# A change to a kernel

A Trainium2 kernel in raw Bass. Each change is traced through the code before it is run; then its result is given, and at the end why.

## The inputs

From the reference program:

~~~python
kernel_name = 'mk_cond_resid_d2_seqx_r8_54c99b'
~~~

The reference program's inputs, by name, type and shape:

~~~text
x: float32 [64, 32, 512]
itok_B_8_3872: int32 [64]
itok_B_2_6: int32 [64]
L0_cond_log_dt: float32 [32]
L0_cond_C: float32 [32, 64, 2]
L0_cond_log_A_real: float32 [32, 64]
L0_cond_A_imag: float32 [32, 64]
L0_cond_D: float32 [32]
L1_cond_W_gate: float32 [1376, 512]
L1_cond_W_up: float32 [1376, 512]
L1_cond_W_down: float32 [512, 1376]
L1_cond_A_gate: float32 [1, 16, 16, 512]
L1_cond_B_gate: float32 [1, 16, 1376, 16]
L1_cond_A_up: float32 [1, 16, 16, 512]
L1_cond_B_up: float32 [1, 16, 1376, 16]
L1_cond_A_down: float32 [1, 16, 16, 1376]
L1_cond_B_down: float32 [1, 16, 512, 16]
~~~

## The kernel

This version passes the check below. Parts that the changes do not touch are left out, as marked.

~~~python
from contextlib import ExitStack
import concourse.bass as bass
from concourse import mybir
F32 = mybir.dt.float32
F32R = mybir.dt.float32r
I32 = mybir.dt.int32
ALU = mybir.AluOpType
ACT = mybir.ActivationFunctionType
P = 128
NB, NH, NL = 64, 32, 512
KB = NL // P
NM = 64
NF = 1376
FB = -(-NF // P)
Q = 32
FLAST = NF - (FB - 1) * P
R = 16
BT = 4
NT = NB // BT
LR = BT * R
CH = [(0, 512), (512, 512), (1024, NF - 1024)]
NC = len(CH)
BLK = [(0, 4), (4, 4), (8, 3)]
WG = 2 * NF
AW = KB * 2 * R
DW = FB * R
DA_W = 288
DB_W = NL - DA_W
RC = 4
PAIRS = NH // 2
PA, PB = 32, 16
HG = 8
NG = NH // HG
LOG2E, LN2_HI = 1.4426950408889634, 0.693359375
LN2_LO = 0.6931471805599453 - LN2_HI
PI = 3.141592653589793
PI_HI = 3.140625
PI_LO = PI - PI_HI
MAGIC = 12582912.0
ABS_BITS = 0x7FFFFFFF
# ... lines 41 to 44 left out
def program(nc, xT, xr, wgu, wd, atab, dtab, btab, bdtab, prm, lens, idx, out):
    top = ExitStack()
    with top:
        def sem(name):
            return top.enter_context(nc.semaphore(name))
        def sb(scope, name, shape, dt=F32):
            return scope.enter_context(nc.sbuf_tensor(name, shape, dt))
        xrow = nc.dram_tensor("xrow", (2 * P, NL), F32, kind="Internal")
        hrow = nc.dram_tensor("hrow", (FB * P, P), F32, kind="Internal")
        kpad = nc.dram_tensor("kpad", (NH, P + NL), F32, kind="Internal")
        w_hi = sb(top, "w_hi", [P, KB, WG], F32R)
        with ExitStack() as landing:
            w_raw = sb(landing, "w_raw", [P, KB, WG])
        w_lo = sb(top, "w_lo", [P, KB, WG], F32R)
        x = sb(top, "x", [P, NH, KB, NB])
        ident = sb(top, "ident", [P, P])
        amask = sb(top, "amask", [P, BT])
        amask_w = sb(top, "amask_w", [LR, NH, BT])
        amask_t = sb(top, "amask_t", [P, LR])
        idx_sb = sb(top, "idx_sb", [1, NB], I32)
        with ExitStack() as pk:
            th = sb(pk, "th", [P, 2, HG, PA + PB])
            rr = sb(pk, "rr", [P, 2, HG, PA + PB])
            ab = sb(pk, "ab", [P, 2, HG, PA + PB])
            e1 = sb(pk, "e1", [P, 2, HG, PA + PB])
            e2 = sb(pk, "e2", [P, 2, HG, PA])
            gg = sb(pk, "gg", [P, NG, HG, PA + PB])
            small = sb(pk, "small", [P, 37, NH])
            lvec = sb(pk, "lvec", [P, PA + PB])
# ... lines 74 to 80 left out
        a_gu = sb(top, "a_gu", [P, KB * 2, BT, R])
        a_raw = sb(top, "a_raw", [P, BT, AW])
        ad_raw = sb(top, "ad_raw", [P, BT, DW])
# ... lines 84 to 93 left out
        x_hi = sb(top, "x_hi", [P, KB, P], F32R)
        x_lo = sb(top, "x_lo", [P, KB, P], F32R)
        with ExitStack() as pa:
            with ExitStack() as pz:
                zeros = sb(pz, "zeros", [NH, P])
            toep = sb(pa, "toep", [P, RC, 2, NL])
            um = sb(pa, "um", [P, RC, 2 * KB * NB])
            lmask = sb(pa, "lmask", [P, KB, NB], I32)
            k_sb = sb(pa, "k_sb", [PA, NG, HG, PB])
# ... lines 103 to 108 stand in the diff
        h_raw = [sb(top, f"h_raw{i}", [P, 4, P]) for i in range(2)]
        t_m = sb(top, "t_m", [P, NH, BT])
        t_hi = sb(top, "t_hi", [P, P], F32R)
        t_lo = sb(top, "t_lo", [P, P], F32R)
# ... lines 113 to 119 left out
        ps_da = top.enter_context(nc.psum_tensor("ps_da", [P, 512], F32))
        ps_db = top.enter_context(nc.psum_tensor("ps_db", [P, 512], F32))
        ps_x = [top.enter_context(nc.psum_tensor(f"ps_x{i}", [P, 512], F32)) for i in range(2)]
# ... lines 123 to 127 left out
        prm_in, len_in, idx_in = sem("prm_in"), sem("len_in"), sem("idx_in")
        x_in = [sem(f"x_in{g}") for g in range(NG)]
        consts, ident_s, amask_ok, amaskw_ok, amask_ps, amaskt_ok = (
            sem("consts"), sem("ident_s"), sem("amask_ok"), sem("amaskw_ok"), sem("amask_ps"), sem("amaskt_ok"))
# ... lines 132 to 142 stand in the diff
        a_in = sem("a_in")
        ag_ok = sem("ag_ok")
        b_in, d_in = sem("b_in"), sem("d_in")
        bd_in = sem("bd_in")
        b_hi, b_lo = sem("b_hi"), sem("b_lo")
        bd_hi, bd_lo = sem("bd_hi"), sem("bd_lo")
        ad_hi, ad_lo = sem("ad_hi"), sem("ad_lo")
        xt_ok, xhi_ok, xlo_ok = sem("xt_ok"), sem("xhi_ok"), sem("xlo_ok")
        a_ps, tm_ok, thi_ok, tlo_ok = sem("a_ps"), sem("tm_ok"), sem("thi_ok"), sem("tlo_ok")
        g_ps, u_ps, silu_ok, act_ok = sem("g_ps"), sem("u_ps"), sem("silu_ok"), sem("act_ok")
# ... lines 153 to 158 stand in the diff
                                                   sem("tdlo_ok"))
        y_ps, y_ok, y_out = sem("y_ps"), sem("y_ok"), sem("y_out")
        def wait(eng, s, v):
            if not isinstance(v, int) or v > 0:
# ... lines 163 to 172 left out
        for c in range(NC):
            for kb in range(KB):
# ... lines 175 to 183 left out
        w_in = [sem(f"w_in{n}") for n in range(len(pieces))]
        w_top, w_rem_pool, w_rem_dve = sem("w_top"), sem("w_rem_pool"), sem("w_rem_dve")
        DT, NAR, DAR, DAI = 8, 9, 10, 11
        def taps_rows(g):
            return bass.AP(tensor=kpad, offset=g * HG * (P + NL) + P, ap=[[PB, PA], [P + NL, HG], [1, PB]])
        def shifted_taps(pair):
            return bass.AP(tensor=kpad, offset=pair * (2 * (P + NL)) + 1, ap=[[1, P], [P + NL, 2], [1, NL]])
        block = top.enter_context(nc.Block())
        @block.sync
        def _(sp):
# ... lines 194 to 199 left out
                             xT[:, h0 * w:(h0 + nh) * w]).then_inc(x_in[g], 16)
            def store_taps(g):
                sp.wait_ge(k_ready, g + 1)
                sp.dma_start(taps_rows(g), k_sb[:, g, :, :]).then_inc(k_out[g], 16)
# ... lines 204 to 210 stand in the diff
                sp.dma_start(um[:, slot, :], xr[bass.ds(pair * P, P), :]).then_inc(um_in[slot], 16)
            def indices(a, q):
                return [sp.value_load(idx_sb[0:1, bass.ds((2 * a + q) * BT + b, 1)], min_val=0, max_val=15)
                        for b in range(BT)]
            def load_a(t, ids):
                wait(sp, ag_ok, t)
                for b in range(BT):
                    src = atab[bass.ds(ids[b], 1), :, :].rearrange("a p n -> (a p) n")
                    sp.dma_start(a_raw[:, b, :], src).then_inc(a_in, 16)
            def load_ad(t, ids):
                wait(sp, ad_lo, t)
                for b in range(BT):
                    src = dtab[bass.ds(ids[b], 1), :, :].rearrange("a p n -> (a p) n")
                    sp.dma_start(ad_raw[:, b, :], src).then_inc(d_in, 16)
# ... lines 225 to 229 left out
            for pair in range(RC):
                load_um(pair, pair, True)
            load_x(0, 0)
            load_x(0, 1)
            for n in range(2 * KB):
                load_piece(n)
# ... lines 236 to 242 stand in the diff
                    load_x(1, pair)
            load_x(2, 0)
            store_taps(1)
            load_x(2, 1)
            for pair in range(RC, 2 * RC):
                load_um(pair, pair - RC, False)
                load_toep(pair, pair - RC, 1)
                if pair >= RC + 2:
                    store_taps(pair - RC)
                    load_x(3, pair - RC - 2)
            def load_b(t, ids):
                wait(sp, u_ps, NC * t)
                for up in range(2):
                    for b in range(BT):
                        src = btab[bass.ds(ids[b], 1), up * R:(up + 1) * R, :].rearrange("a r n -> (a r) n")
                        sp.dma_start(b_raw[up * LR + b * R:up * LR + (b + 1) * R, :], src).then_inc(b_in, 16)
            def load_bd(t, ids):
                wait(sp, bd_lo, t)
                for b in range(BT):
                    src = bdtab[bass.ds(ids[b], 1), :, :].rearrange("a r n -> (a r) n")
                    sp.dma_start(bd_raw[b * R:(b + 1) * R, :], src).then_inc(bd_in, 16)
            def store_x(t, slot):
                sp.wait_ge(xsq_ok, t + 1)
                for part in range(P // Q):
                    src = x_sq[part * Q:(part + 1) * Q, :].rearrange("q (k j p) -> q k j p", p=Q, k=KB)
                    into = bass.AP(tensor=xrow, offset=slot * P * NL + part * Q,
                                   ap=[[NL, Q], [P, KB], [Q * NL, P // Q], [1, Q]])
                    sp.dma_start(into, src).then_inc(xrow_out, 16)
            def load_y(t, slot, into):
                wait(sp, y_out, 16 * t)
                sp.dma_start(into, xrow.ap()[slot * P:(slot + 1) * P, :]).then_inc(y_in, 16)
# ... lines 274 to 289 left out
            def store_h(t, c):
                col, w = CH[c]
                sp.wait_ge(hsq_ok, NC * t + c + 1)
                for part in range(P // Q):
                    rows = x_sq if c == 1 else h_sq
                    src = rows[part * Q:(part + 1) * Q, 0:w].rearrange("q (f t) -> q f t", t=Q)
                    into = bass.AP(tensor=hrow, offset=col * P + part * Q, ap=[[P, Q], [Q * P, w // Q], [1, Q]])
                    sp.dma_start(into, src).then_inc(h_out[c], 16)
            def load_h(t, c):
# ... lines 299 to 301 left out
                src = bass.AP(tensor=hrow, offset=f0 * P * P, ap=[[P, P], [P * P, full], [1, P]])
                sp.dma_start(h_raw[c % 2][:, 0:full, :], src).then_inc(h_in[c], 16)
# ... lines 304 to 307 left out
            def body(a, q, k, last):
# ... lines 309 to 325 left out
                if last:
                    sp.wait_ge(htlo_ok, (NC + 1) * t)
# ... lines 328 to 341 left out
        def _(pool):
            nc.gpsimd.memset(zeros[:, :], 0.0).then_inc(consts, 1)
            nc.gpsimd.iota(lvec[:, 0:PA], pattern=[[PB, PA]], base=0, channel_multiplier=0,
                           allow_small_or_imprecise_dtypes=True).then_inc(consts, 1)
            nc.gpsimd.iota(lvec[:, PA:PA + PB], pattern=[[1, PB]], base=0, channel_multiplier=0,
                           allow_small_or_imprecise_dtypes=True).then_inc(consts, 1)
# ... lines 348 to 353 stand in the diff
                                    pattern=[[-1, P]], channel_multiplier=1).then_inc(ident_s, 1)
            nc.gpsimd.memset(amask[:, :], SCALE).then_inc(amask_ok, 1)
            pool.wait_ge(amask_ok, 1)
            for h in range(2):
                v = amask[h * LR:(h + 1) * LR, :]
                nc.gpsimd.affine_select(out=v, in_=v, compare_op=ALU.is_ge, fill=0.0, base=0,
                                        pattern=[[-R, BT]], channel_multiplier=1).then_inc(amask_ok, 1)
            pool.wait_ge(amask_ok, 3)
            for h in range(2):
                v = amask[h * LR:(h + 1) * LR, :]
                nc.gpsimd.affine_select(out=v, in_=v, compare_op=ALU.is_ge, fill=0.0, base=R - 1,
                                        pattern=[[R, BT]], channel_multiplier=-1).then_inc(amask_ok, 1)
            def rem_part(n):
                pool.wait_ge(w_top, n + 1)
                nc.gpsimd.tensor_tensor(pieces[n][3], pieces[n][1], pieces[n][2].bitcast(F32),
# ... lines 369 to 375 stand in the diff
            pool.wait_ge(a_in, 16 * BT)
            pack_a(0)
            def body(a, q, k, last):
                if not last:
                    t = 2 * a + q + 1
# ... lines 381 to 391 stand in the diff
        def _(act):
            def top_part(n):
                act.wait_ge(w_in[n], 16)
                nc.scalar.copy(pieces[n][2], pieces[n][1]).then_inc(w_top, 1)
            def magnitudes(g):
                for h in range(g * HG, (g + 1) * HG):
                    ins = nc.scalar.activation(gg[:, g, h - g * HG, :], lvec[:, :], ACT.Exp, scale=small[:, DAR, h:h + 1])
                ins.then_inc(mag_done, 1)
            def trig(g):
# ... lines 401 to 404 left out
                nc.scalar.activation(e1[0:NM, s, :, :], ab[0:NM, s, :, :], ACT.Sin, bias=half_pi[0:NM, :],
                                     scale=-1.0).then_inc(trig_done, 1)
                nc.scalar.activation(e1[NM:P, s, :, :], rr[NM:P, s, :, :], ACT.Sin).then_inc(trig_done, 1)
                nc.scalar.activation(e2[0:NM, s, :, :], rr[0:NM, s, :, 0:PA], ACT.Sin).then_inc(trig_done, 1)
                nc.scalar.activation(e2[NM:P, s, :, :], ab[NM:P, s, :, 0:PA], ACT.Sin, bias=half_pi[NM:P, :],
                                     scale=-1.0).then_inc(trig_done, 1)
            act.wait_ge(amask_ok, 5)
            nc.scalar.copy(amask_w[:, :, :], amask[0:LR, :].unsqueeze(1).broadcast_to([LR, NH, BT])).then_inc(amaskw_ok, 1)
            act.wait_ge(consts, 5)
            act.wait_ge(dar_ok, 1)
            magnitudes(0)
            act.wait_ge(ang_in, 1)
            nc.scalar.activation(small[:, 16, :], small[:, 14, :], ACT.Sin).then_inc(ang_out, 1)
# ... lines 418 to 425 stand in the diff
            trig(2)
            for n in range(2, 4):
                top_part(n)
            trig(3)
            for n in range(4, 2 * KB):
# ... lines 431 to 437 stand in the diff
                wait(act, u_ps, NC * t)
                nc.scalar.copy(b_top[:, :], b_raw[:, :]).then_inc(b_hi, 1)
            def ht_hi_part(t, c):
                f0, nf = BLK[c]
                raw, full = h_raw[c % 2], nf if c < NC - 1 else nf - 1
                act.wait_ge(h_in[c], 16 * (1 + nf - full) * (t + 1))
                wait(act, down_ps, NC * (t - 1) + c + 1)
# ... lines 445 to 447 left out
            def turned_hi_part(c):
                f0, nf = BLK[c]
                ps, full = ps_turn[c], nf if c < NC - 1 else nf - 1
                act.wait_ge(ht_ps, c + 1)
                nc.scalar.copy(ht_hi[:, f0:f0 + full, :],
                               ps[:, 0:full * P].rearrange("p (f t) -> p f t", t=P)).then_inc(hthi_ok, 1)
                if full < nf:
                    nc.scalar.copy(ht_hi[0:FLAST, f0 + full, :], ps[0:FLAST, full * P:nf * P]).then_inc(hthi_ok, 1)
            def ad_hi_part(t):
                act.wait_ge(d_in, 16 * BT * (t + 1))
                wait(act, down_ps, NC * t)
                nc.scalar.copy(wd_hi[:, :, NL:NL + LR].rearrange("p f (b r) -> p f b r", r=R),
                               ad_raw[:, :, :].rearrange("p b (f r) -> p f b r", r=R)).then_inc(ad_hi, 1)
            def bd_hi_part(t):
                act.wait_ge(bd_in, 16 * BT * (t + 1))
                wait(act, y_ps, t)
                nc.scalar.copy(bd_spl[0:LR, :], bd_raw[:, :]).then_inc(bd_hi, 1)
            def body(a, q, k, last):
                t = 2 * a + q
                def silu(c):
                    n = NC * t + c
                    act.wait_ge(g_ps, n + 1)
# ... lines 470 to 515 left out
            nc.scalar.copy(x_hi[:, :, 0:(NH - 4) * BT], xt[:, :, 0:(NH - 4) * BT]).then_inc(x0_hi, 1)
            act.wait_ge(xt_ok, 2)
            nc.scalar.copy(x_hi[:, :, (NH - 4) * BT:P], xt[:, :, (NH - 4) * BT:P]).then_inc(xhi_ok, 1)
            act.wait_ge(k_ready, NG)
# ... lines 520 to 525 left out
            td_hi_part(NT - 1)
        @block.vector
        def _(dve):
            count = [0]
# ... lines 530 to 539 stand in the diff
                return small[:, i:i + n, :]
            V = nc.vector
            def exp_parts(src, at, n, beside=None):
                def step(ins, i):
                    chain(ins, True, beside, i)
                q_, s_, r_, k_ = sm(at, n), sm(at + n, n), sm(at + 2 * n, n), sm(at + 3 * n, n)
                step(V.tensor_scalar(r_, src, 88.0, -87.0, ALU.min, ALU.max), 0)
                step(V.tensor_scalar(s_, r_, LOG2E, MAGIC + 127.0, ALU.mult, ALU.add), 1)
                step(V.tensor_scalar(k_, s_, MAGIC + 127.0, None, ALU.subtract), 2)
                step(V.tensor_scalar(s_.bitcast(I32), s_.bitcast(I32), 23, None, ALU.logical_shift_left), 3)
                step(V.scalar_tensor_tensor(out=r_, in0=k_, scalar=-LN2_HI, in1=r_, op0=ALU.mult, op1=ALU.add), 4)
                step(V.scalar_tensor_tensor(out=r_, in0=k_, scalar=-LN2_LO, in1=r_, op0=ALU.mult, op1=ALU.add), 5)
                step(V.tensor_scalar(q_, r_, 1 / 5040, None, ALU.mult), 6)
# ... lines 553 to 558 stand in the diff
            step(V.memset(sgn[NM:P, :], -1.0), False)
            prm_ = lambda i, n=1: prm_sb[:, i:i + n, :]
            dve.wait_ge(prm_in, 16)
            AI2, C1AI, C0AI, N2, WR, WI, U = 22, 23, 24, 25, 26, 27, 28
            def mode_step(i):
                C0, C1, AI = prm_(3), prm_(4), prm_(2)
                ops = (lambda: V.tensor_tensor(sm(AI2), AI, AI, ALU.mult),
# ... lines 566 to 580 stand in the diff
                       lambda: V.tensor_tensor(sm(WI), sm(WI), sm(N2), ALU.mult),
                       lambda: V.tensor_scalar(sm(U), sm(WR), sgn[:, :], 2.0, ALU.mult, ALU.mult),
                       lambda: V.tensor_scalar(sm(U + 1), sm(WI), sgn[:, :], -2.0, ALU.mult, ALU.mult),
# ... lines 584 to 590 stand in the diff
                                   op1=ALU.mult).then_inc(dar_ok, 1)
            step(V.tensor_tensor(sm(DAI), prm_(2), sm(DT), ALU.mult))
            dve.wait_ge(consts, 5)
            def phase_step(g, i):
                s = g % 2
                hs = slice(g * HG, (g + 1) * HG)
                shape = [P, HG, PA + PB]
                t_, r_, a_ = th[:, s], rr[:, s], ab[:, s]
                if i > 0:
                    dve.wait_ge(phase_done, 5 * g + i)
                if i == 0:
                    ins = V.tensor_tensor(r_, small[:, DAI, hs].unsqueeze(2).broadcast_to(shape),
                                          lvec[:, :].unsqueeze(1).broadcast_to(shape), ALU.mult)
                elif i == 1:
                    ins = V.tensor_scalar(t_, r_, 1 / PI, MAGIC, ALU.mult, ALU.add)
                elif i == 2:
                    ins = V.tensor_scalar(a_, t_, MAGIC, None, ALU.subtract)
                elif i == 3:
                    ins = V.scalar_tensor_tensor(out=r_, in0=a_, scalar=-PI_HI, in1=r_, op0=ALU.mult, op1=ALU.add)
                elif i == 4:
                    ins = V.scalar_tensor_tensor(out=r_, in0=a_, scalar=-PI_LO, in1=r_, op0=ALU.mult, op1=ALU.add)
                else:
                    ins = V.tensor_scalar(a_.bitcast(I32), r_.bitcast(I32), ABS_BITS, None, ALU.bitwise_and)
                ins.then_inc(phase_done if i < 5 else trig_in, 1)
            def phases(g, first=0):
                for i in range(first, 6):
                    phase_step(g, i)
            def length_mask_step(i):
                if i == 0:
                    dve.wait_ge(len_in, 16)
                    V.tensor_copy(len_f[:, :], len_i[:, :]).then_inc(mask_done, 1)
                elif i <= KB:
                    if i == 1:
# ... lines 624 to 652 stand in the diff
            products = sm(PROD, 4).rearrange("p (g c) h -> p g c h", g=2)
            step(V.tensor_tensor(sm(25, 2), products[:, :, 0, :], products[:, :, 1, :], ALU.add))
            def taps(g):
                dve.wait_ge(k_ps, g + 1)
                step(V.tensor_copy(k_sb[:, g, :, :], ps_k[g % 2][0:PA, 0:HG * PB].rearrange("a (h b) -> a h b", b=PB)))
                V.scalar_tensor_tensor(out=k_sb[0:1, g, :, 0], in0=k_sb[0:1, g, :, 0], scalar=1.0,
                                       in1=prm_sb[0:1, 5, g * HG:(g + 1) * HG], op0=ALU.add,
                                       op1=ALU.add).then_inc(k_ready, 1)
            def tables(g):
                s = g % 2
                hs = slice(g * HG, (g + 1) * HG)
# ... lines 664 to 669 stand in the diff
                dve.wait_ge(trig_done, 4 * g + 4)
                w_ = ab[:, s, :, 0:PA]
                step(V.tensor_tensor(w_, c1[:, :, 0:PA], pr, ALU.mult), False)
                step(V.tensor_tensor(c2, c2, pi_, ALU.mult))
                step(V.tensor_tensor(c2, c2, w_, ALU.add))
                V.tensor_tensor(c2, c2, g_[:, :, 0:PA], ALU.mult).then_inc(tab_ready, 1)
                V.tensor_tensor(c1[:, :, PA:], c1[:, :, PA:], g_[:, :, PA:], ALU.mult).then_inc(tab_ready, 1)
            def add_conv(pair):
                dve.wait_ge(conv_ps, pair + 1)
                dve.wait_ge(x_in[2 * pair // HG], 32)
                V.copy_predicated(x[:, 2 * pair:2 * pair + 2, :, :].rearrange("p h k b -> p h (k b)"),
                                  lmask[:, :, :].rearrange("p k b -> p (k b)").unsqueeze(1).broadcast_to([P, 2, KB * NB]),
                                  ps_c[pair % RC][:, :].rearrange("p (h n) -> p h n", h=2)).then_inc(x1_ok, 1)
# ... lines 683 to 689 left out
            def rem_part(n):
                dve.wait_ge(w_top, n + 1)
                V.tensor_tensor(pieces[n][3], pieces[n][1], pieces[n][2].bitcast(F32),
                                ALU.subtract).then_inc(w_rem_dve, 1)
# ... lines 694 to 717 left out
            def x_lo_part(t):
                dve.wait_ge(xhi_ok, t + 1)
                V.tensor_tensor(x_lo[:, :, :], xt[:, :, :], x_hi[:, :, :].bitcast(F32),
                                ALU.subtract).then_inc(xlo_ok, 1)
# ... lines 722 to 725 left out
            def b_lo_part(t):
                dve.wait_ge(b_hi, t + 1)
                V.tensor_tensor(b_rem[:, :], b_raw[:, :], b_top[:, :].bitcast(F32), ALU.subtract).then_inc(b_lo, 1)
            def ad_lo_part(t):
                dve.wait_ge(ad_hi, t + 1)
                cols = lambda w: w[:, :, NL:NL + LR].rearrange("p f (b r) -> p f b r", r=R)
                V.tensor_tensor(cols(wd_lo), ad_raw[:, :, :].rearrange("p b (f r) -> p f b r", r=R),
                                cols(wd_hi).bitcast(F32), ALU.subtract).then_inc(ad_lo, 1)
            def bd_lo_part(t):
                dve.wait_ge(bd_hi, t + 1)
                V.tensor_tensor(bd_spl[LR:P, :], bd_raw[:, :], bd_spl[0:LR, :].bitcast(F32),
                                ALU.subtract).then_inc(bd_lo, 1)
# ... lines 738 to 740 left out
            def finish(t, y, da, db):
# ... lines 742 to 746 left out
                V.tensor_tensor(y[:, 0:DA_W], y[:, 0:DA_W], da[:, 0:DA_W], ALU.add).then_inc(y_ok, 1)
                V.tensor_tensor(y[:, DA_W:NL], y[:, DA_W:NL], db[:, 0:DB_W], ALU.add).then_inc(y_ok, 1)
            def ht_lo_part(t, c, turned=False):
# ... lines 750 to 752 left out
                dve.wait_ge(hthi_ok, (NC + 1) * t + c + 1 + (c == NC - 1))
                V.tensor_tensor(ht_lo[:, f0:f0 + full, :], raw[:, 0:full, :], ht_hi[:, f0:f0 + full, :].bitcast(F32),
                                ALU.subtract).then_inc(htlo_ok, 1)
                if full < nf:
                    V.tensor_tensor(ht_lo[0:FLAST, f0 + full, :], raw[0:FLAST, full, :],
                                    ht_hi[0:FLAST, f0 + full, :].bitcast(F32), ALU.subtract).then_inc(htlo_ok, 1)
# ... lines 759 to 764 left out
            def body(a, q, k, last):
# ... lines 766 to 794 left out
                V.tensor_tensor(t_m[:, :, :], ps_x[1][:, 0:P].rearrange("p (h b) -> p h b", b=BT),
                                amask[:, :].unsqueeze(1).broadcast_to([P, NH, BT]), ALU.mult).then_inc(tm_ok, 1)
                dve.wait_ge(thi_ok, t + 1)
                V.tensor_tensor(t_lo[:, :], t_m[:, :, :].rearrange("p h b -> p (h b)"), t_hi[:, :].bitcast(F32),
                                ALU.subtract).then_inc(tlo_ok, 1)
# ... lines 800 to 803 left out
                if k > 0:
                    bd_lo_part(t - 1)
                    ht_lo_part(t - 1, 2)
                if k == 0:
# ... lines 808 to 819 stand in the diff
                if not last:
                    square_x(t + 1)
                if k > 0:
                    td_m_part(t - 1, ps_db)
                if k > 0 and not last:
# ... lines 825 to 827 left out
            def first_x_lo(h0, h1):
                cols = slice(h0 * BT, h1 * BT)
                return V.tensor_tensor(x_lo[:, :, cols], xt[:, :, cols], x_hi[:, :, cols].bitcast(F32),
                                       ALU.subtract)
# ... lines 832 to 836 left out
            select_conv(PAIRS - 1, 0, BT).then_inc(x0_sel, 1)
# ... lines 838 to 840 left out
            select_conv(PAIRS - 1, BT, NB).then_inc(x1_ok, 1)
# ... lines 842 to 853 left out
        def _(pe):
            T = nc.tensor
            def taps(g):
                s = g % 2
                pe.wait_ge(tab_ready, 2 * g + 2)
                if g >= 2:
                    pe.wait_ge(k_ready, g - 1)
                for h in range(HG):
                    last = T.matmul(ps_k[s][0:PA, h * PB:(h + 1) * PB], e2[:, s, h, :], e1[:, s, h, PA:PA + PB],
                                    start=True, stop=True)
# ... lines 864 to 874 stand in the diff
                                        v, start=(d == 0), stop=(d == KB - 1))
                last.then_inc(conv_ps, 1)
            pe.wait_ge(amaskw_ok, 1)
            pe.wait_ge(ident_s, 2)
            T.transpose(ps_x[1][:, 0:LR], amask_w[:, :, :].rearrange("p h b -> p (h b)"),
# ... lines 880 to 888 left out
            for pair in range(RC, PAIRS):
                conv(pair)
            def lora_a(t):
                pe.wait_ge(ag_ok, t + 1)
# ... lines 893 to 895 left out
                else:
                    pe.wait_ge(act_ok, NC * t)
                for kb in range(KB):
                    w = a_gu[:, 2 * kb:2 * kb + 2, :, :].rearrange("p g b r -> p (g b r)")
                    ins = T.matmul(ps_x[1][:, 0:P], w, xt[:, kb, :], start=(kb == 0), stop=(kb == KB - 1))
                ins.then_inc(a_ps, 1)
            def down(f, bank, into):
                rows = P if f < FB - 1 else FLAST
                ps, c0, c1 = ((into[0], 0, DA_W), (into[1], DA_W, NL + LR))[bank]
                for hs, ws in ((ht_hi, wd_hi), (ht_hi, wd_lo), (ht_lo, wd_hi)):
                    ins = T.matmul(ps[:, 0:c1 - c0], hs[0:rows, f, :], ws[0:rows, f, c0:c1],
# ... lines 907 to 909 left out
            def down_chunk(t, c):
                pe.wait_ge(htlo_ok, (NC + 1) * t + c + 1 + (c == NC - 1))
                if c < NC - 1:
                    for f in range(BLK[c][0], BLK[c][0] + BLK[c][1]):
                        for bank in range(2):
                            ins = down(f, bank, (ps_da, ps_db))
                else:
                    for f in range(BLK[c][0], FB):
                        ins = down(f, 1, (ps_da, ps_db))
                    ins.then_inc(ad_ps, 1)
                    for f in range(BLK[c][0], FB):
                        ins = down(f, 0, (ps_da, ps_db))
                ins.then_inc(down_ps, 1)
            def transpose_td(t):
                pe.wait_ge(td_ok, t + 1)
                T.transpose(ps_x[0][:, 0:P], td_m[:, :, :].rearrange("p a r -> p (a r)"), ident[:, :]).then_inc(td_ps, 1)
            def down_lora(t, into):
                pe.wait_ge(tdlo_ok, t + 1)
                pe.wait_ge(bd_lo, t + 1)
                for ts, end in ((td_hi, False), (td_lo, True)):
                    T.matmul(into[0][:, 0:DA_W], ts[:, :], bd_spl[:, 0:DA_W], start=False, stop=end)
                    ins = T.matmul(into[1][:, 0:DB_W], ts[:, :], bd_spl[:, DA_W:NL], start=False, stop=end,
                                   skip_group_check=True)
                ins.then_inc(y_ps, 1)
            def lora_b(t, c):
# ... lines 935 to 939 left out
                gate.then_inc(g_ps, 1)
                up.then_inc(u_ps, 1)
            def transpose_act(t, c):
                f0, nf = BLK[c]
                pe.wait_ge(act_ok, NC * t + c + 1)
                for f in range(nf):
                    rows = P if f0 + f < FB - 1 else FLAST
                    ins = T.transpose(ps_turn[c][0:rows, f * P:(f + 1) * P], h_act[:, f * P:f * P + rows], ident[:, :])
                ins.then_inc(ht_ps, 1)
            def body(a, q, k, last):
                t = 2 * a + q
                def base(c, up):
                    w = CH[c][1]
                    ps = (ps_up if up else ps_gate)[c]
                    col = chunk_col(c, up)
                    if k == 0 and not up:
                        pe.wait_ge(w_rem_pool, (c + 1) * KB)
                    if c == 0 and not up:
                        if k == 0:
                            pe.wait_ge(x0_lo, 1)
                        pe.wait_ge(xlo_ok, t + 1)
                    if k > 0 and not up:
                        pe.wait_ge(act_ok, NC * (t - 1) + c + 1)
                    if c == 2 and up:
# ... lines 964 to 971 stand in the diff
                base(0, 1)
                base(1, 0)
                if k > 1:
                    down_lora(t - 2, (ps_da, ps_db))
# ... lines 976 to 982 stand in the diff
                    lora_b(t, c)
                if k > 0:
                    pe.wait_ge(w_rem_dve, len(pieces) - NP_POOL)
# ... lines 986 to 988 left out
                    for c in range(NC):
                        down_chunk(t - 1, c)
                        if last:
# ... lines 992 to 994 left out
            pe.wait_ge(htlo_ok, (NC + 1) * end + 1)
# ... lines 996 to 998 left out
            pe.wait_ge(htlo_ok, (NC + 1) * end + 2)
# ... lines 1000 to 1005 left out
            pe.wait_ge(htlo_ok, (NC + 1) * NT)
            for f in range(8, FB):
                ins = down(f, 1, z)
            ins.then_inc(ad_ps, 1)
            for f in range(8, FB):
                ins = down(f, 0, z)
            ins.then_inc(down_ps, 1)
            transpose_td(end)
            down_lora(end, z)
def kernel(x, itok_B_8_3872, itok_B_2_6, L0_cond_log_dt, L0_cond_C, L0_cond_log_A_real, L0_cond_A_imag, L0_cond_D,
# ... lines 1016 to 1032 left out
    a_gu = np.stack([a_g, a_u], axis=1).transpose(0, 4, 3, 1, 2).reshape(n_ad, P, KB * 2 * R)
# ... lines 1034 to 1047 left out
    ins = [nc.dram_tensor(k, v.shape, mybir.dt.from_np(v.dtype), kind="ExternalInput").ap() for k, v in arrays.items()]
# ... lines 1049 to 1053 left out
~~~

## The check

Each version is built for the chip and then run in the instruction-level simulator with its race detector on. The run must end, and the outputs must be finite and agree with the reference within bounds. A version can fail by a data race, a semaphore race, a deadlock, NaN or inf, wrong values, a read of memory that it has not written, or a refusal by the build. The simulator fills memory that was never written with NaN and refuses most reads of bytes that still belong to an earlier tile.

## Change 1, to the kernel above

~~~diff
--- before.py
+++ after.py
@@ -103,6 +103,7 @@
         bd_spl = sb(top, "bd_spl", [P, NL], F32R)
         h_act = sb(top, "h_act", [P, 512])
         spare = sb(top, "spare", [P, 1])
+        zero = sb(top, "zero", [P, 1])
         y_sb = sb(top, "y_sb", [P, NL])
         h_sq = sb(top, "h_sq", [P, 512])
         x_sq = sb(top, "x_sq", [P, NL])
@@ -132,11 +133,13 @@
         dar_ok = sem("dar_ok")
         phase_done, mask_done = sem("phase_done"), sem("mask_done")
         steps = sem("steps")
+        scaled = sem("scaled")
         mag_done, trig_in, trig_done = sem("mag_done"), sem("trig_in"), sem("trig_done")
         ang_in, ang_out, tab_ready = sem("ang_in"), sem("ang_out"), sem("tab_ready")
         k_ps, k_ready, zero_out = sem("k_ps"), sem("k_ready"), sem("zero_out")
         k_out = [sem(f"k_out{g}") for g in range(NG)]
         toep_in = [sem(f"toep_in{i}") for i in range(RC)]
+        toep_half = sem("toep_half")
         um_in = [sem(f"um_in{i}") for i in range(RC)]
         conv_ps, x1_ok = sem("conv_ps"), sem("x1_ok")
         x0_hi, x0_lo, x0_sel = sem("x0_hi"), sem("x0_lo"), sem("x0_sel")
@@ -153,6 +156,8 @@
         hsq_ok, ht_ps, hthi_ok, htlo_ok = sem("hsq_ok"), sem("ht_ps"), sem("hthi_ok"), sem("htlo_ok")
         h_in = [sem(f"h_in{c}") for c in range(NC)]
         h_out = [sem(f"h_out{c}") for c in range(NC)]
+        base_ps = sem("base_ps")
+        zero_ok = sem("zero_ok")
         ad_ps = sem("ad_ps")
         xsq_ok, xrow_out, y_in, y_last = sem("xsq_ok"), sem("xrow_out"), sem("y_in"), sem("y_last")
         down_ps, td_ok, td_ps, tdhi_ok, tdlo_ok = (sem("down_ps"), sem("td_ok"), sem("td_ps"), sem("tdhi_ok"),
@@ -204,7 +209,12 @@
             def load_toep(pair, slot, group):
                 sp.wait_ge(k_out[group], 16)
                 wait(sp, conv_ps, pair - RC + 1)
-                sp.dma_start(toep[:, slot, :, :], shifted_taps(pair)).then_inc(toep_in[slot], 16)
+                if pair == 0:
+                    for h in range(2):
+                        sp.dma_start(toep[:, slot, h, :], shifted_taps(pair)[:, h, :]).then_inc(
+                            toep_half if h == 0 else toep_in[slot], 16)
+                else:
+                    sp.dma_start(toep[:, slot, :, :], shifted_taps(pair)).then_inc(toep_in[slot], 16)
             def load_um(pair, slot, first):
                 if not first:
                     sp.wait_ge(conv_ps, pair - RC + 1)
@@ -236,7 +246,6 @@
             sp.wait_ge(idx_in, 16)
             ids0 = indices(0, 0)
             sp.wait_ge(zero_out, 16)
-            store_taps(0)
             for pair in range(RC):
                 load_toep(pair, pair, 0)
                 if pair < 2:
@@ -348,6 +357,7 @@
             nc.gpsimd.iota(lcol[:, :], pattern=[[P, KB]], base=0, channel_multiplier=1,
                            allow_small_or_imprecise_dtypes=True).then_inc(consts, 1)
             nc.gpsimd.memset(half_pi[:, :], PI / 2).then_inc(consts, 1)
+            nc.gpsimd.memset(zero[:, :], 0.0).then_inc(zero_ok, 1)
             nc.gpsimd.memset(ident[:, :], 0.0).then_inc(ident_s, 1)
             pool.wait_ge(ident_s, 1)
             nc.gpsimd.affine_select(out=ident[:, :], in_=ident[:, :], compare_op=ALU.not_equal, fill=1.0, base=0,
@@ -369,7 +379,9 @@
                                         ALU.subtract).then_inc(w_rem_pool, 1)
             def pack_a(t):
                 src = a_raw[:, :, :].rearrange("p b (k r) -> p k b r", r=R)
-                nc.gpsimd.tensor_copy(a_gu[:, :, :, :], src).then_inc(ag_ok, 1)
+                none = zero[:, :].unsqueeze(2).unsqueeze(3).broadcast_to([P, KB * 2, BT, R])
+                nc.gpsimd.tensor_tensor(a_gu[:, :, :, :], src, none, ALU.subtract).then_inc(ag_ok, 1)
+            pool.wait_ge(zero_ok, 1)
             pool.wait_ge(k_ready, NG)
             for n in range(NP_POOL):
                 rem_part(n)
@@ -381,11 +393,11 @@
                     pool.wait_ge(xsq_ok, t)
                     pool.wait_ge(xlo_ok, t)
                     pool.wait_ge(a_ps, t)
-                    pool.wait_ge(a_in, 16 * BT * (t + 1))
                     pool.wait_ge(x1_ok, PAIRS)
                     nc.gpsimd.tensor_copy(xt[:, :, :].rearrange("p k (h b) -> p k h b", b=BT),
                                           x[:, :, :, bass.ds(t * BT, BT)].rearrange("p h k b -> p k h b")
                                           ).then_inc(xt_ok, 1)
+                    pool.wait_ge(a_in, 16 * BT * (t + 1))
                     pack_a(t)
             tiles(pool, body)
         @block.scalar
@@ -418,8 +430,11 @@
             nc.scalar.activation(small[:, 17, :], small[:, 15, :], ACT.Sin, bias=half_pi[:, :],
                                  scale=-1.0).then_inc(ang_out, 1)
             trig(0)
-            for g in range(1, NG):
-                magnitudes(g)
+            magnitudes(1)
+            magnitudes(2)
+            act.wait_ge(k_ready, 1)
+            act.dma_start(taps_rows(0), k_sb[:, 0, :, :]).then_inc(k_out[0], 16)
+            magnitudes(3)
             trig(1)
             for n in range(0, 2):
                 top_part(n)
@@ -431,7 +446,7 @@
                 top_part(n)
             def x_hi_part(t):
                 act.wait_ge(xt_ok, t + 2)
-                act.wait_ge(g_ps, NC * (t - 1) + 1)
+                act.wait_ge(base_ps, t)
                 nc.scalar.copy(x_hi[:, :, :], xt[:, :, :]).then_inc(xhi_ok, 1)
             def b_hi_part(t):
                 act.wait_ge(b_in, 16 * 2 * BT * (t + 1))
@@ -530,10 +545,18 @@
             def chain(ins, now, beside=None, i=0):
                 count[0] += 1
                 ins.then_inc(steps, 1)
+                mine = count[0]
                 if beside is not None:
                     beside(i)
                 if now:
-                    dve.wait_ge(steps, count[0])
+                    dve.wait_ge(steps, mine)
+            def behind(done, back):
+                if len(done) >= back:
+                    dve.wait_ge(steps, done[-back])
+            def side(ins, done):
+                count[0] += 1
+                ins.then_inc(steps, 1)
+                done.append(count[0])
             def step(ins, now=True):
                 chain(ins, now)
             def sm(i, n=1):
@@ -553,6 +576,7 @@
                 for i, c in enumerate((1 / 720, 1 / 120, 1 / 24, 1 / 6, 1 / 2, 1.0), 7):
                     step(V.scalar_tensor_tensor(out=q_, in0=q_, scalar=c, in1=r_, op0=ALU.add, op1=ALU.mult), i)
                 return q_, s_
+            half_done, residue_done = [], []
             def stt(o, i, i0, s, i1, op0, op1):
                 step(V.scalar_tensor_tensor(out=sm(o), in0=sm(i0), scalar=s, in1=i1, op0=op0, op1=op1))
             step(V.memset(sgn[0:NM, :], 1.0), False)
@@ -566,15 +590,15 @@
                        lambda: V.tensor_tensor(sm(C1AI), C1, AI, ALU.mult),
                        lambda: V.tensor_tensor(sm(C0AI), C0, AI, ALU.mult))
                 if i < len(ops):
-                    step(ops[i](), False)
+                    side(ops[i](), residue_done)
             def residue_step(i):
                 C0, C1 = prm_(3), prm_(4)
                 ops = (lambda: V.tensor_tensor(sm(N2), sm(NAR), sm(NAR), ALU.mult),
+                       lambda: V.tensor_tensor(sm(WR), C0, sm(NAR), ALU.mult),
                        lambda: V.tensor_tensor(sm(N2), sm(N2), sm(AI2), ALU.add),
+                       lambda: V.tensor_tensor(sm(WI), C1, sm(NAR), ALU.mult),
                        lambda: V.reciprocal(sm(N2), sm(N2)),
-                       lambda: V.tensor_tensor(sm(WR), C0, sm(NAR), ALU.mult),
                        lambda: V.tensor_tensor(sm(WR), sm(C1AI), sm(WR), ALU.subtract),
-                       lambda: V.tensor_tensor(sm(WI), C1, sm(NAR), ALU.mult),
                        lambda: V.scalar_tensor_tensor(out=sm(WI), in0=sm(WI), scalar=-1.0, in1=sm(C0AI), op0=ALU.mult,
                                                       op1=ALU.subtract),
                        lambda: V.tensor_tensor(sm(WR), sm(WR), sm(N2), ALU.mult),
@@ -584,7 +608,8 @@
                        lambda: V.tensor_scalar(sm(U + 2), sm(WI), -2.0, None, ALU.mult),
                        lambda: V.tensor_scalar(sm(U + 3), sm(WR), -2.0, None, ALU.mult))
                 if i < len(ops):
-                    step(ops[i](), False)
+                    behind(residue_done, 2)
+                    side(ops[i](), residue_done)
             q_, s_ = exp_parts(prm_(0, 2), 0, 2, mode_step)
             step(V.scalar_tensor_tensor(out=sm(8, 2), in0=q_, scalar=1.0, in1=s_, op0=ALU.add, op1=ALU.mult))
             V.scalar_tensor_tensor(out=sm(DAR), in0=sm(NAR), scalar=-1.0, in1=sm(DT), op0=ALU.mult,
@@ -624,29 +649,55 @@
                         dve.wait_ge(mask_done, 1)
                     V.tensor_scalar(lmask[:, i - 1, :], len_f[:, :], lcol[:, i - 1:i], None,
                                     ALU.is_gt).then_inc(mask_done, 1)
-            beside = lambda i: phase_step(0, i)
-            chain(V.tensor_scalar(sm(12), sm(DAI), 0.5, None, ALU.mult), True, beside, 0)
-            chain(V.tensor_scalar(sm(13), sm(12), 1 / PI, MAGIC, ALU.mult, ALU.add), True, beside, 1)
-            chain(V.tensor_scalar(sm(13), sm(13), MAGIC, None, ALU.subtract), True, beside, 2)
-            chain(V.scalar_tensor_tensor(out=sm(14), in0=sm(13), scalar=-PI_HI, in1=sm(12), op0=ALU.mult, op1=ALU.add),
-                  True, beside, 3)
-            chain(V.scalar_tensor_tensor(out=sm(14), in0=sm(13), scalar=-PI_LO, in1=sm(14), op0=ALU.mult, op1=ALU.add),
-                  True, beside, 4)
-            V.tensor_scalar(sm(15).bitcast(I32), sm(14).bitcast(I32), ABS_BITS, None, ALU.bitwise_and).then_inc(ang_in, 1)
-            phase_step(0, 5)
+            def half_step(i):
+                behind(half_done, 1)
+                ops = (lambda: V.tensor_scalar(sm(12), sm(DAI), 0.5, None, ALU.mult),
+                       lambda: V.tensor_scalar(sm(13), sm(12), 1 / PI, MAGIC, ALU.mult, ALU.add),
+                       lambda: V.tensor_scalar(sm(13), sm(13), MAGIC, None, ALU.subtract),
+                       lambda: V.scalar_tensor_tensor(out=sm(14), in0=sm(13), scalar=-PI_HI, in1=sm(12), op0=ALU.mult,
+                                                      op1=ALU.add),
+                       lambda: V.scalar_tensor_tensor(out=sm(14), in0=sm(13), scalar=-PI_LO, in1=sm(14), op0=ALU.mult,
+                                                      op1=ALU.add))
+                if i < len(ops):
+                    side(ops[i](), half_done)
+                else:
+                    V.tensor_scalar(sm(15).bitcast(I32), sm(14).bitcast(I32), ABS_BITS, None,
+                                    ALU.bitwise_and).then_inc(ang_in, 1)
+            def beside(i):
+                if i < 6:
+                    half_step(i)
+                    phase_step(0, i)
+                else:
+                    residue_step(2 * i - 12)
+                    residue_step(2 * i - 11)
             dve.wait_ge(dar_ok, 1)
-            q_, s_ = exp_parts(sm(DAR), 0, 1, residue_step)
+            q_, s_ = exp_parts(sm(DAR), 0, 1, beside)
             SI, CO, EM, S2, C2, SC, XR, YI, PROD = 16, 17, 4, 19, 18, 21, 5, 6, 32
+            dve.wait_ge(steps, count[0])
             dve.wait_ge(ang_out, 2)
+            e1_0, e2_0, g_0 = e1[:, 0], e2[:, 0], gg[:, 0]
+            def signs(i):
+                dve.wait_ge(mag_done, 1)
+                V.scalar_tensor_tensor(out=g_0.bitcast(I32), in0=th[:, 0].bitcast(I32), scalar=31, in1=g_0.bitcast(I32),
+                                       op0=ALU.logical_shift_left, op1=ALU.bitwise_xor).then_inc(scaled, 1)
+            def scaled_e1(i):
+                dve.wait_ge(trig_done, 2)
+                dve.wait_ge(scaled, 1)
+                V.tensor_tensor(e1_0, e1_0, g_0, ALU.mult).then_inc(tab_ready, 1)
+            def scaled_e2(i):
+                dve.wait_ge(trig_done, 4)
+                V.tensor_tensor(e2_0, e2_0, g_0[:, :, 0:PA], ALU.mult).then_inc(scaled, 1)
             step(V.tensor_tensor(sm(EM), q_, s_, ALU.mult), False)
             step(V.tensor_tensor(sm(S2), sm(SI), sm(SI), ALU.mult), False)
-            step(V.tensor_tensor(sm(SC), sm(SI), sm(CO), ALU.mult))
+            chain(V.tensor_tensor(sm(SC), sm(SI), sm(CO), ALU.mult), True, signs)
             step(V.scalar_tensor_tensor(out=sm(EM), in0=s_, scalar=-1.0, in1=sm(EM), op0=ALU.add, op1=ALU.add), False)
             step(V.tensor_scalar(sm(C2), sm(S2), -2.0, 1.0, ALU.mult, ALU.add), False)
             step(V.tensor_scalar(sm(SC), sm(SC), 2.0, None, ALU.mult))
             step(V.tensor_tensor(sm(XR), sm(C2), sm(EM), ALU.mult), False)
-            step(V.scalar_tensor_tensor(out=sm(YI), in0=sm(EM), scalar=1.0, in1=sm(SC), op0=ALU.add, op1=ALU.mult))
-            step(V.scalar_tensor_tensor(out=sm(XR), in0=sm(S2), scalar=-2.0, in1=sm(XR), op0=ALU.mult, op1=ALU.add))
+            chain(V.scalar_tensor_tensor(out=sm(YI), in0=sm(EM), scalar=1.0, in1=sm(SC), op0=ALU.add, op1=ALU.mult),
+                  True, scaled_e1)
+            chain(V.scalar_tensor_tensor(out=sm(XR), in0=sm(S2), scalar=-2.0, in1=sm(XR), op0=ALU.mult, op1=ALU.add),
+                  True, scaled_e2)
             step(V.tensor_tensor(sm(PROD, 4).rearrange("p (g c) h -> p g c h", g=2),
                                  sm(XR, 2).unsqueeze(1).broadcast_to([P, 2, 2, NH]),
                                  sm(U, 4).rearrange("p (g c) h -> p g c h", g=2), ALU.mult))
@@ -664,6 +715,12 @@
                 t_, g_, c1, c2 = th[:, s], gg[:, g], e1[:, s], e2[:, s]
                 pr = small[:, 25, hs].unsqueeze(2).broadcast_to([P, HG, PA])
                 pi_ = small[:, 26, hs].unsqueeze(2).broadcast_to([P, HG, PA])
+                if g == 0:
+                    step(V.tensor_tensor(ab[:, 0, :, 0:PA], c1[:, :, 0:PA], pr, ALU.mult), False)
+                    dve.wait_ge(scaled, 2)
+                    step(V.tensor_tensor(c2, c2, pi_, ALU.mult))
+                    V.tensor_tensor(c2, c2, ab[:, 0, :, 0:PA], ALU.add).then_inc(tab_ready, 1)
+                    return
                 dve.wait_ge(mag_done, g + 1)
                 step(V.scalar_tensor_tensor(out=g_.bitcast(I32), in0=t_.bitcast(I32), scalar=31, in1=g_.bitcast(I32),
                                             op0=ALU.logical_shift_left, op1=ALU.bitwise_xor))
@@ -808,12 +865,12 @@
                     x_lo_part(t + 1)
                 for c in range(NC):
                     gated(c)
+                    if c == 2 and k > 0 and not last:
+                        x_lo_part(t + 1)
                     if last:
                         ht_lo_part(t, c, True)
                     else:
                         square_h(c)
-                if k > 0 and not last:
-                    x_lo_part(t + 1)
                 if k == 0:
                     for n in range(NP_GU + 3, NP_GU + 6):
                         rem_part(n)
@@ -864,11 +921,13 @@
                 last.then_inc(k_ps, 1)
             def conv(pair):
                 slot = pair % RC
-                pe.wait_ge(toep_in[slot], 16 * (pair // RC) + 16)
+                pe.wait_ge(toep_half if pair == 0 else toep_in[slot], 16 * (pair // RC) + 16)
                 pe.wait_ge(um_in[slot], 16 * (pair // RC) + 16)
                 wait(pe, x1_ok, pair - RC + 1)
                 for h in range(2):
                     at = h * KB * NB
+                    if pair == 0 and h == 1:
+                        pe.wait_ge(toep_in[0], 16)
                     for d in range(KB):
                         v = um[:, slot, h * KB * NB:h * KB * NB + (KB - d) * NB]
                         last = T.matmul(ps_c[slot][:, at + d * NB:at + KB * NB], toep[:, slot, h, d * P:(d + 1) * P],
@@ -964,8 +1023,9 @@
                         pe.wait_ge(tm_ok, t + 1)
                     for kb in range(KB):
                         for xs, ws in ((x_hi, w_hi), (x_hi, w_lo), (x_lo, w_hi)):
-                            T.matmul(ps[:, 0:w], xs[:, kb, :], ws[:, kb, col:col + w],
-                                     start=(kb == 0 and xs is x_hi and ws is w_hi), stop=False)
+                            ins = T.matmul(ps[:, 0:w], xs[:, kb, :], ws[:, kb, col:col + w],
+                                           start=(kb == 0 and xs is x_hi and ws is w_hi), stop=False)
+                    return ins
                 base(0, 0)
                 if k > 1:
                     transpose_td(t - 2)
@@ -976,7 +1036,7 @@
                 base(1, 1)
                 lora_a(t)
                 base(2, 0)
-                base(2, 1)
+                base(2, 1).then_inc(base_ps, 1)
                 pe.wait_ge(tlo_ok, t + 1)
                 pe.wait_ge(b_lo, t + 1)
                 for c in range(NC):
~~~

### Trace

1. The hunks in order.
 - New `zero` [P,1], entered in `top` right after `spare`.
 - New semaphores `scaled`, `toep_half`, `base_ps`, `zero_ok`.
 - `load_toep(0)` splits into two DMAs.
 - SP loses `store_taps(0)`.
 - Pool memsets `zero`. `pack_a` becomes a subtract of broadcast `zero`, behind `zero_ok`, and the `a_in` wait moves after the `xt` copy.
 - ACT issues the group 0 taps store. `x_hi_part` waits on `base_ps`.
 - `chain` waits on `mine`; `behind` and `side` appear, and the residue order changes.
 - Half-angle, phase and residue work is folded into the second `exp_parts`. Group 0 table scaling moves under the EM/SC chain, and `tables(0)` is shortened.
 - `x_lo_part` moves to after `gated(2)`.
 - `conv(0)` waits per head. `base` returns its last matmul, which increments `base_ps`.

2. `zero`: where does it lie? `sb(scope, ...)` enters a scoped tensor, and the bytes are freed when the scope closes. The code uses this on purpose: `w_raw` sits in `landing`, which closes before `w_lo` is entered; `zeros` sits in `pz`, which closes before `toep`. `pa` closes after `k_sb`, and the next entries in `top` are `bd_spl`, `h_act`, `spare`, `zero`. They start at the base of `pa`.
 - `toep` [P, 4, 2, 512] fp32 is 16384 bytes from that base; slot s spans 4096·s to 4096·s+4095.
 - `bd_spl` takes 0..2047 and `h_act` 2048..4095. `spare` starts at 4096.
 - `zero` follows at 4100, or a few tens of bytes later if entries are padded. Either way it is inside `toep[:, 1, 0, :]`, on all 128 partitions.

3. When are those bytes live under each name? Pool writes `nc.gpsimd.memset(zero[:, :], 0.0)` near its start. SP then runs `load_toep(pair, pair, 0)` for pairs 0..3; pair 1 writes slot 1, including the bytes of `zero`. Slot 1 is rewritten by pairs 5, 9 and 13. Pool's first read is in `pack_a(0)`, after `zero_ok` 1, `k_ready` NG, the `rem_part` waits on `w_top`, and `a_in` 64. `k_ready` 4 needs taps of group 3; group 0 reached `k_ready` 1 long before, which released `k_out[0]` and pair 1's load. So the memset value is expected to have been replaced by Toeplitz taps before the read.

4. Is the read at least ordered with the slot 1 DMAs? Pair 13 belongs to group 3 (heads 26, 27), so its load waits `k_out[3]`, which follows `k_ready` 4, and `conv_ps` >= 10. Pool passes the same `k_ready` 4 and waits on neither `toep_in[1]`, `conv_ps` nor `x1_ok` before `pack_a(0)`; its `x1_ok` wait is in the body, for later tiles. `w_top` comes from ACT, whose printed path to `top_part` has no convolution wait. The placing of `load_a(0)` is left out. The Trainium skill's DMA page says two DMAs on one queue are not ordered and only the full completion semaphore shows landed data. In the other direction, nothing tells SP before its slot 1 loads that Pool has read `zero`. The Pool read and the slot 1 DMA write are therefore unordered on the printed lines. This is a data race, and the bytes read are wrong as well.

5. Later tiles: `pack_a(t)` for t >= 1 runs after `x1_ok` PAIRS, so the race is gone, but `zero` then holds the last Toeplitz values and is never rewritten. `a_gu` would be `src` minus a per-partition tap, which is wrong again.

6. Operands of the new subtract: both inputs are SBUF fp32, and the broadcast runs along free dimensions from [P,1,1,1] to [P,8,4,16]. It is legal on Pool.

7. Taps store: does dropping the `zero_out` order matter? `taps_rows(0)` starts at column P of each `kpad` row and covers 32·16 = 512 columns. `zeros` is [NH, P], the size of columns 0..127; the store of it is left out. SP still waits `zero_out` before `load_toep`, and `k_out[0]` before reading. ACT waits `k_ready` 1 before the DMA. A deadlock would need DVE to want `trig(1)` before `taps(0)`; those call lines are left out.

8. `toep_half`: pair 0 raises `toep_half` to 16 (head 0) and `toep_in[0]` to 16 (head 1). `conv(0)` waits each; `conv(4)` waits `toep_in[0]` 32, reached by pair 0 plus pair 4. The counts agree.

9. Residue with `behind(..., 2)`: index 2 (N2 + AI2) needs index 0; index 4 needs 2; 5 needs 1; 6 needs 3; 7 needs 5 and 4; 8 needs 6 and 4; 9 needs 7; 10 needs 8; 11 and 12 need 8 and 7. Every distance is at least 2. `beside` runs i = 6..12, giving indices 0..13, and 13 operations exist, so all are issued. Half-angle operations wait one back, and i = 5 raises `ang_in`. Slots 12..15 and 22..31 are clear of the 0..3 used by `exp_parts`. `dve.wait_ge(steps, count[0])` closes the tail.

10. Group 0 tables: `signs` waits `mag_done` 1 and raises `scaled` to 1; `scaled_e1` waits `trig_done` 2 and `scaled` 1; `scaled_e2` waits `trig_done` 4. `tables(0)` overwrites `ab[:, 0]` only after that. Its read of scaled `e1` sits behind `steps` counts of instructions issued later on the same FIFO engine. `tab_ready` still gets two per group. The algebra g·(e1·pr + e2·pi) is unchanged.

11. `x_hi_part(t)`: `base_ps` >= t means tile t-1's last base product has finished, after all its reads of `x_hi` and `x_lo`. `x_lo_part` follows `xhi_ok`, so it inherits that. Its placing against ACT's body is left out.

12. Weighing: the side work and the new semaphores hold on the printed lines. The fault is `zero`, entered after `pa` closes, so it shares bytes with `toep` slot 1 while `toep` is still being loaded. The unordered Pool read against the slot 1 DMAs should be reported first. A refusal of the read as another tile's bytes is the next likely form, then wrong values. The forecast is a failure by data race on `zero` against `toep`.

Verdict before the run: it fails with a data race (chance of passing: 6 in 100).

### Result

The version read memory that it had not written, or went out of bounds.

~~~text
RuntimeError: Attempt to read data for sbuf tensor zero (id: 50) accessed memory that's potentially conflicting with
  - toep (line 51, 
~~~

## Trying a fix

Step 2 already found it. The message's `zero` (id: 50) is the constant entered after `pa` closes; its conflict, `toep (line 51, `, is cut there. `zero` needs bytes of its own throughout, so it is entered in `top` before `pk` and `pa` open. No other tensor is new.

~~~diff
--- before.py
+++ after.py
@@ -63,4 +63,5 @@
         amask_t = sb(top, "amask_t", [P, LR])
         idx_sb = sb(top, "idx_sb", [1, NB], I32)
+        zero = sb(top, "zero", [P, 1])
         with ExitStack() as pk:
             th = sb(pk, "th", [P, 2, HG, PA + PB])
@@ -104,5 +105,4 @@
         h_act = sb(top, "h_act", [P, 512])
         spare = sb(top, "spare", [P, 1])
-        zero = sb(top, "zero", [P, 1])
         y_sb = sb(top, "y_sb", [P, NL])
         h_sq = sb(top, "h_sq", [P, 512])
~~~

Entered before `pk`, `zero` shares no bytes with a closed scope, so the early memset survives until every `pack_a` read. The tensors between shift by one small entry, and the total while `pa` is open grows by 4 bytes or its padded size; the total after `pa` should stay about the same. A full SBUF is a small risk. A hidden fault in the regrouped Vector steps or in the left-out call order weighs more, though the printed counts agree. Chance of passing: 85 in 100.

The patched version passed the check.

The run confirms that an entry for `zero` before `pk` and `pa` ends the refused read, and that the total still fits; the patched version was not run on a chip. The patch cures the fault. It adds no wait and gives up no overlap and no part of the change. Its two hunks are one move and were tested together.

## Why change 1 failed

The deciding rule is the stated check's: it refuses most reads of bytes that still belong to an earlier tile, this one among them, even where that read is ordered after the other tile's write. Before the change `pack_a` was a `tensor_copy` with no constant operand, so it read no constant from bytes that `pa` uses.

A chip would be harmed (not run). By the code, `pack_a(t)` for later tiles runs after `x1_ok` reaches `PAIRS`, so it subtracts leftover `toep` contents. Without padding, at byte 4100 partition p holds `kpad` column p + 2, a tap where that column is at least 128, so partitions 126 and 127 are wrong.

The trace in hindsight. Steps 2 and 3 found the real cause; step 12 chose the wrong form of failure. It ranked the unordered read against the slot 1 loads first and put "A refusal of the read as another tile's bytes" second. For tiles from t = 1 step 5 showed that the order holds, so a race of the read could only be possible at t = 0, while the ownership fault stands on every schedule. Ranking the certain fault above the possible one points to the refused read. Step 4's "This is a data race" says more than its lines show: `base` waits for `w_rem_pool` up to 12, while the printed `top_part` calls cover only pieces 0 to 7, so later calls that Pool's `rem_part` waits for are left out, as is the place of `load_a(0)`.

Steps 3 and 5 also overstate the damage. `shifted_taps` starts at `pair * (2 * (P + NL)) + 1` with step 1 per partition, and taps begin at column P. So at byte 4100 or a few tens of bytes later most partitions read padding columns, which the size of `zeros` suggests are zero (its store is left out), and only the last few read taps.

The race named at t = 0 is absent from the patched version, since `zero` no longer shares bytes with `toep`.

To carry over. When a change adds a constant buffer written once early, check in which scope it is entered and whether an earlier, closed scope reuses its bytes before the last read; a wait that orders the read after that reuse does not lift the ownership refusal.
